# Batch 0 feature path: every x tile given its own buffer and loaded ahead, with the copy, square, scale and sum steps reordered on all engines

A Trainium2 kernel in raw Bass, reviewed for correctness before it was run.

## The reference

~~~python
import numpy as np
import jax
import jax.numpy as jnp
def _softmax(x, axis=-1):
    return jax.nn.softmax(x, axis=axis)
def _gelu(x):
    return jax.nn.gelu(x, approximate=True)
def _silu(x):
    return jax.nn.silu(x)
def _sigmoid(x):
    return jax.nn.sigmoid(x)
def _layernorm(x, axis=-1, eps=1e-05):
    m = jnp.mean(x, axis=axis, keepdims=True)
    v = jnp.var(x, axis=axis, keepdims=True)
    return (x - m) / jnp.sqrt(v + eps)
def _scatter_add(tgt, idx, src, axis=0):
    return tgt.at[idx].add(src)
def _segment_sum(src, seg, n):
    return jax.ops.segment_sum(src, seg, n)
kernel_name = 'mk_cond_resid_d2_seqx_r2_c152d2'
def setup_inputs(seed: int=0):
    np.random.seed(seed)
    _w = jnp.asarray
    def _rec_inputs():
        import jax
        import jax.numpy as jnp
        _rk = jax.random.key(seed)
        x = 8.748e-05 + 1 * jax.random.normal(jax.random.fold_in(_rk, 1), (4, 1024, 1024), jnp.float32)
        _lenS = 1024 - jax.random.randint(jax.random.fold_in(_rk, 7), (4,), 0, max(1, 1024 // 4) + 1, jnp.int32)
        _lenS2 = 1024 - jax.random.randint(jax.random.fold_in(_rk, 8), (4,), 0, max(1, 1024 // 4) + 1, jnp.int32)
        fside_BxSx1_0 = -0.00499425 + 1.0058 * jax.random.normal(jax.random.fold_in(_rk, 11), (4, 1024, 1), jnp.float32)
        cond_2048 = 0.00513981 + 1.0024 * jax.random.normal(jax.random.fold_in(_rk, 12), (4, 1024), jnp.float32)
        return (x, fside_BxSx1_0, cond_2048)
    x, fside_BxSx1_0, cond_2048 = _rec_inputs()
    def _L0_cond_setup():
        import jax, jax.numpy as jnp
        import numpy as np
        G, N, K = (16, 1024, 10240)
        key = jax.random.key(seed)
        k1, k2, k3 = jax.random.split(key, 3)
        return {'emb_s': jax.random.normal(k1, (G, N, 1), dtype=jnp.float32), 'emb_t': jax.random.normal(k2, (G, 1, N), dtype=jnp.float32), 'attention_weights': jax.random.normal(k3, (G, N, N), dtype=jnp.float32), 'k': K}
    _L0_cond_all = _L0_cond_setup()
    _L0_cond_in = {k: v for k, v in _L0_cond_all.items() if k in ()}
    del _L0_cond_all
    def _L1_cond_setup():
        import jax, jax.numpy as jnp
        import numpy as np
        HEADS = 16
        EPS = 1e-06
        def _rms_norm(x, g):
            xf = x.astype(jnp.float32)
            y = xf * jax.lax.rsqrt(jnp.mean(xf * xf, axis=-1, keepdims=True) + EPS)
            return y.astype(x.dtype) * g
        key = jax.random.key(seed)
        ks = jax.random.split(key, 6)
        b, n, dim, emb_dim = (4, 1024, 1024, 1024)
        d_head = dim // HEADS
        return {'x': jax.random.normal(ks[0], (b, n, dim), jnp.float32), 'emb': jax.random.normal(ks[1], (b, 1, emb_dim), jnp.float32), 'W_emb': jax.random.normal(ks[2], (emb_dim, 2 * dim), jnp.float32) * emb_dim ** (-0.5), 'b_emb': jnp.zeros((2 * dim,), jnp.float32), 'g_norm': jnp.ones((dim,), jnp.float32), 'W_qkv': jax.random.normal(ks[3], (dim, 3 * dim), jnp.float32) * dim ** (-0.5), 'g_q': jnp.ones((d_head,), jnp.float32), 'g_k': jnp.ones((d_head,), jnp.float32), 'W_out': jax.random.normal(ks[4], (dim, dim), jnp.float32) * dim ** (-0.5)}
    _L1_cond_all = _L1_cond_setup()
    _L1_cond_in = {k: v for k, v in _L1_cond_all.items() if k in ('W_emb', 'b_emb', 'g_norm', 'W_qkv', 'g_q', 'g_k', 'W_out')}
    del _L1_cond_all
    return {'x': x, 'fside_BxSx1_0': fside_BxSx1_0, 'cond_2048': cond_2048, 'L1_cond_W_emb': _L1_cond_in['W_emb'], 'L1_cond_b_emb': _L1_cond_in['b_emb'], 'L1_cond_g_norm': _L1_cond_in['g_norm'], 'L1_cond_W_qkv': _L1_cond_in['W_qkv'], 'L1_cond_g_q': _L1_cond_in['g_q'], 'L1_cond_g_k': _L1_cond_in['g_k'], 'L1_cond_W_out': _L1_cond_in['W_out']}
def reference(x, fside_BxSx1_0, cond_2048, L1_cond_W_emb, L1_cond_b_emb, L1_cond_g_norm, L1_cond_W_qkv, L1_cond_g_q, L1_cond_g_k, L1_cond_W_out):
    import jax
    import jax.numpy as jnp
    def _L0_cond_ref(emb_s, emb_t, attention_weights, k):
        import jax, jax.numpy as jnp
        import numpy as np
        G, N, K = (16, 1024, 10240)
        g, n = (emb_s.shape[0], emb_s.shape[1])
        adj = emb_s * emb_t
        att = jax.nn.softmax(attention_weights, axis=-1) * (1.0 / np.sqrt(n).astype(np.float32))
        adj = adj * att
        diag = jnp.arange(n)
        adj = adj.at[:, diag, diag].set(-jnp.inf)
        flat = adj.reshape(g, n * n)
        _, idx = jax.lax.top_k(flat, k)
        rows = jnp.arange(g)[:, None]
        out = jnp.zeros((g, n * n), dtype=adj.dtype).at[rows, idx].set(1.0)
        return out.reshape(g, n, n)
    def _L1_cond_ref(x, emb, W_emb, b_emb, g_norm, W_qkv, g_q, g_k, W_out):
        import jax, jax.numpy as jnp
        import numpy as np
        HEADS = 16
        EPS = 1e-06
        def _rms_norm(x, g):
            xf = x.astype(jnp.float32)
            y = xf * jax.lax.rsqrt(jnp.mean(xf * xf, axis=-1, keepdims=True) + EPS)
            return y.astype(x.dtype) * g
        b, n, dim = x.shape
        h = HEADS
        d = dim // h
        scale_shift = emb @ W_emb + b_emb
        scale, shift = jnp.split(scale_shift, 2, axis=-1)
        xn = _rms_norm(x, g_norm) * (1.0 + scale) + shift
        qkv = xn @ W_qkv
        qkv = qkv.reshape(b, n, 3, h, d)
        q, k, v = jnp.moveaxis(qkv, 2, 0)
        q = jnp.swapaxes(q, 1, 2)
        k = jnp.swapaxes(k, 1, 2)
        v = jnp.swapaxes(v, 1, 2)
        q = _rms_norm(q, g_q)
        k = _rms_norm(k, g_k)
        logits = jnp.einsum('bhqd,bhkd->bhqk', q, k) * d ** (-0.5)
        attn = jax.nn.softmax(logits, axis=-1)
        o = jnp.einsum('bhqk,bhkd->bhqd', attn, v)
        o = jnp.swapaxes(o, 1, 2).reshape(b, n, dim)
        return o + o @ W_out
    x = x + _L0_cond_ref(fside_BxSx1_0, cond_2048[:, None, :], x, 10240)
    x = x + _L1_cond_ref(x, cond_2048[:, None, :], L1_cond_W_emb, L1_cond_b_emb, L1_cond_g_norm, L1_cond_W_qkv, L1_cond_g_q, L1_cond_g_k, L1_cond_W_out)
    return x
_drawn_inputs = setup_inputs
def setup_inputs(seed=0):
    import zlib
    import numpy as np
    out = dict(_drawn_inputs(seed))
    spreads = {'L1_cond_b_emb': (0.0, 0.1),
     'L1_cond_g_norm': (1.0, 0.6),
     'L1_cond_g_q': (1.0, 0.6),
     'L1_cond_g_k': (1.0, 0.6)}
    factors = {}
    for name, (base, spread) in spreads.items():
        noise = np.random.default_rng([zlib.crc32(name.encode()), seed]).standard_normal(out[name].shape)
        drawn = base * np.exp(spread * noise) if base else spread * noise
        out[name] = jnp.asarray(drawn.astype(out[name].dtype))
    for name, factor in factors.items():
        out[name] = (out[name] * factor).astype(out[name].dtype)
    return out
~~~

## The kernel before

This version passed the check below.

Parts that the change does not touch are left out, as marked.

~~~python
from contextlib import ExitStack
import concourse.bass as bass
from concourse import mybir
F32 = mybir.dt.float32
F32R = mybir.dt.float32r
BF16 = mybir.dt.bfloat16
I32 = mybir.dt.int32
U8 = mybir.dt.uint8
ALU = mybir.AluOpType
ACT = mybir.ActivationFunctionType
AX = mybir.AxisListType.X
P = 128
LOWEST = -3.4028234663852886e38
SIGN = -2147483648
def wait(e, sem, value):
    if not isinstance(value, int) or value > 0:
        e.wait_ge(sem, value)
def wait_apart(e, sem, value, passed):
    e.wait_ge(sem, value)
    if not isinstance(value, int):
        e.sem_inc(passed, 1)
def cond_block(nc, x, s_in, cond, w_emb, b_emb, g_norm, w_qkv, g_q, g_k, w_out, out, ctx):
    B, N, D = x.shape
    T = N // P
    KT = D // P
    DH = g_q.shape[0]
    HEADS = D // DH
    PAIRS = HEADS // 2
    TOPK = 10240
    STEPS = 32
    WARM = 8
    WIDE = 256
    SHARE = 7 * (N // 2)
    EPS = 1e-6
    HALF = N // 2
    CHUNK = T * N // 4
    NC = B * KT
    assert T == 8 and KT == 8 and PAIRS == 8 and HALF == 512 and DH == 64
    def sem(name):
        return ctx.enter_context(nc.semaphore(name))
    def sb(name, shape, dt=F32):
        return ctx.enter_context(nc.sbuf_tensor(name, shape, dt))
    inner = ExitStack()
    wo_low = inner.enter_context(nc.sbuf_tensor("wo_low", [P, KT, N], F32R))
# ... lines 45 to 52 left out
    last_low = inner.enter_context(nc.sbuf_tensor("last_low", [P, N], F32R))
    piece_high = inner.enter_context(nc.sbuf_tensor("piece_high", [P, HALF], F32R))
# ... lines 55 to 80 left out
    xh = inner.enter_context(nc.sbuf_tensor("xh", [P, KT, N], F32R))
    xl = inner.enter_context(nc.sbuf_tensor("xl", [P, 2, KT, P], F32R))
    heads_t = inner.enter_context(nc.sbuf_tensor("heads_t", [P, N], F32))
    ph = inner.enter_context(nc.sbuf_tensor("ph", [P, 3, N], F32R))
    pl = inner.enter_context(nc.sbuf_tensor("pl", [P, 3, N], F32R))
    wl = inner.enter_context(nc.sbuf_tensor("wl", [P, KT, 3, P], F32R))
    vh = inner.enter_context(nc.sbuf_tensor("vh", [P, 2, T, 2, DH + 1], F32R))
    vl = inner.enter_context(nc.sbuf_tensor("vl", [P, 2, T, 2, DH + 1], F32R))
    sB0 = inner.enter_context(nc.sbuf_tensor("sB0", [P, 4, N], F32R))
    sA0 = inner.enter_context(nc.sbuf_tensor("sA0", [P, 4, N], F32R))
    sB1 = inner.enter_context(nc.sbuf_tensor("sB1", [P, 4, N], F32R))
    sA1 = inner.enter_context(nc.sbuf_tensor("sA1", [P, 4, N], F32R))
# ... lines 93 to 95 left out
    wemb_v = inner.enter_context(nc.sbuf_tensor("wemb", [P, KT, 2 * N], F32))
    inner.enter_context(nc.sbuf_tensor("below_wf", [P, N], F32))
    wf = inner.enter_context(nc.sbuf_tensor("wf", [P, KT, 3, P], F32))
    vhf = inner.enter_context(nc.sbuf_tensor("vhf", [P, 2, T, 2, DH + 1], F32))
    inner.enter_context(nc.sbuf_tensor("below_wo", [P, 2 * T * 2 * (DH + 1)], F32))
    wo = [inner.enter_context(nc.sbuf_tensor(f"wo{r}", [P, KT, N], F32)) for r in range(2)]
    inner.close()
    inner = ExitStack()
    inner.enter_context(nc.sbuf_tensor("below_heads", [P, KT * N + 2 * KT * P], F32))
    heads_r = inner.enter_context(nc.sbuf_tensor("heads_r", [P, N], F32R))
    inner.enter_context(nc.sbuf_tensor("below_wo_high", [P, 14 * N + 3 * KT * P + 4 * T * 2 * (DH + 1)], F32))
    wo_high = inner.enter_context(nc.sbuf_tensor("wo_high", [P, KT, N], F32R))
    inner.close()
    inner = ExitStack()
    xhf = inner.enter_context(nc.sbuf_tensor("xhf", [P, KT, N], F32))
    x67 = inner.enter_context(nc.sbuf_tensor("x67", [P, 2, N], F32))
    inner.enter_context(nc.sbuf_tensor("below_xtmp", [P, N], F32))
    xtmp = inner.enter_context(nc.sbuf_tensor("xtmp", [P, 6, HALF], F32))
    pf = inner.enter_context(nc.sbuf_tensor("pf", [P, 3, N], F32))
    inner.close()
    inner = ExitStack()
    inner.enter_context(nc.sbuf_tensor("below_xlo", [P, KT * N + 3 * N], F32))
    xlo = inner.enter_context(nc.sbuf_tensor("xlo", [P, 6, HALF], F32R))
    inner.enter_context(nc.sbuf_tensor("below_xlo2", [P, 2 * N], F32))
    xlo2 = inner.enter_context(nc.sbuf_tensor("xlo2", [P, 2, HALF], F32R))
    inner.close()
    sb("below_x", [P, 2 * KT * N + N + 3 * KT * P + 4 * T * 2 * (DH + 1)])
    xin, xr, eqm, scn = [], [], [], []
    for r in range(2):
        xin.append(sb(f"xin{r}", [P, 2, N]))
        xr.append(sb(f"xr{r}", [P, 4, N]))
        eqm.append(sb(f"eqm{r}", [P, N]))
        scn.append(sb(f"scn{r}", [P, N]))
    def side(b):
        return b % 2 if b else 1
    spare = scn[1]
    def x_at(b, t):
        return x67[:, t - 6, :] if t >= 6 else xin[side(b)][:, t % 2, :]
    def low_at(k):
        return xlo[:, k, :] if k < 6 else xlo2[:, k - 6, :]
    def full_at(k):
        return xtmp[:, k, :] if k < 6 else pf[:, 2, (k - 6) * HALF:(k - 5) * HALF]
    def tri(b):
        return scn[side(b)][:, 3 * P:4 * P]
    params = spare[0:NC + 24, 0:P]
    gqk = spare[:, 2 * P:3 * P].rearrange("p (a d) -> p a d", a=2)
    w_full, w_high, w_low = (a[:].rearrange("p k s c -> p (k s c)") for a in (wf, wh, wl))
    tb = otok[:].rearrange("p t c -> p (t c)")
    mask = xr[1][:].rearrange("p a n -> p (a n)").bitcast(BF16)
    ones = stage[:].rearrange("p a n -> p (a n)").bitcast(BF16)[:, 0:HALF]
    whole_cuts = [0, 3072, 5632, 7168, T * N]
    part_cuts = [0, 2048, 3584, T * N - SHARE]
    def cuts_of(z):
        return whole_cuts if z in (0, STEPS) else part_cuts
    def masks_before(z):
        return 0 if z == 0 else len(whole_cuts) - 1 + (z - 1) * (len(part_cuts) - 1)
    first_equal = xr[0][:].rearrange("p a n -> p (a n)").bitcast(BF16)
    first_above = eqm[0][:].bitcast(BF16).rearrange("p (r n) -> p r n", r=2)
    first_rank = eqm[1]
    first_junk = xin[0][:].rearrange("p a n -> p (a n)").bitcast(BF16).rearrange("p (r n) -> p r n", r=2)
    ident_b = scn[0][:].bitcast(BF16)[:, 0:P]
    cond_rows = pf[0:B, 0:2, :]
    xres, yout = pf[:, 0, :], pf[:, 1, :]
    pst = ctx.enter_context(nc.psum_tensor("pst", [P, 4, HALF], F32))
    ppv = ctx.enter_context(nc.psum_tensor("ppv", [P, 2, HALF], F32))
    pax = ctx.enter_context(nc.psum_tensor("pax", [P, 2, HALF], F32))
    paxr = pax[:].bitcast(F32R)
    d_par, d_wemb, d_gqk, d_s, d_tb, d_w, d_wo = (
        sem(n) for n in ("d_par", "d_wemb", "d_gqk", "d_s", "d_tb", "d_w", "d_wo"))
    d_key = [sem(f"d_key{t}") for t in range(T)]
    d_xin = [sem(f"d_xin{t}") for t in range(2)]
    d_x67 = [sem(f"d_x67{t}") for t in range(2)]
    d_x1 = [sem(f"d_x1{t}") for t in range(2)]
    d_res = [sem(f"d_res{t}") for t in range(2)]
    d_y = [sem(f"d_y{t}") for t in range(2)]
    c_pool, c_cst, c_par, c_parT, c_cnd, c_rows, c_cndT = (
        sem(n) for n in ("c_pool", "c_cst", "c_par", "c_parT", "c_cnd", "c_rows", "c_cndT"))
    k_max, k_key, k_exp, k_diag = sem("k_max"), sem("k_key"), sem("k_exp"), sem("k_diag")
# ... lines 174 to 195 left out
    oT_scr = nc.dram_tensor("oT_scr", [D, N], F32, kind="Internal").ap()
    xl_scr = nc.dram_tensor("xl_scr", [T, P, KT * P], F32, kind="Internal").ap()
    xl_parts = xl_scr.rearrange("t p (k c) -> p t k c", k=KT)
    w_scr = nc.dram_tensor("w_scr", [PAIRS, P, 2, KT * 3 * P], F32, kind="Internal").ap()
    wo_high_scr = nc.dram_tensor("wo_high_scr", [P, KT, N], F32, kind="Internal").ap()
    wo_scr = nc.dram_tensor("wo_scr", [P, KT, N], F32, kind="Internal").ap()
# ... lines 202 to 221 left out
    CST = 2
    PIECES = 2 * KT
# ... lines 224 to 236 left out
    class Sync:
        def __init__(self, e):
            self.e = e
        def setup(self):
# ... lines 241 to 253 left out
            e.wait_ge(o_wi, 1)
            e.dma_start(wo_scr, wo[0][:]).then_inc(d_wos, 16)
        def load_keys(self, b):
            e = self.e
# ... lines 258 to 265 left out
        def full_w(self, n):
            wait(self.e, d_wst, 32 * n)
            for s in range(3):
                self.e.dma_start(wf[:, :, s, :], wqkv_v[:, :, s, n, :]).then_inc(d_w, 16)
# ... lines 270 to 289 left out
        def search_alone(self, b):
            pass
        def x_tile(self, b, t):
            s = d_xin[t % 2] if t < 6 else d_x67[t % 2]
            self.e.dma_start(x_at(b, t), x_v[b, :, t, :]).then_inc(s, 16)
        def keep_tile(self, b, t):
            e = self.e
            e.wait_ge(f_x1, T * b + t + 1)
            e.dma_start(out_v[b, :, t, :], x_at(b, t)).then_inc(d_x1[t % 2], 16)
        def next_tile(self, b, t):
            e = self.e
            e.wait_ge(d_x1[t % 2], 16 * (T // 2 * b + t // 2 + 1))
            e.wait_ge(f_xr, T * b + t + 1)
            self.x_tile(b, t + 2)
        def boundary(self, ob, fb, kb):
            e = self.e
            if ob is not None:
                e.wait_ge(t_pv, CST + T * 2 * PAIRS * (ob + 1))
            if fb is not None:
                self.x_tile(fb, 0)
                self.x_tile(fb, 1)
            if ob is not None:
                for j in range(2):
                    e.wait_ge(d_x1[j], 16 * (T // 2) * (ob + 1))
                for c in range(2):
                    self.residual(ob, 0, c)
                e.wait_ge(t_tk, 2 * PAIRS * (ob + 1))
                self.heads_tile(ob, 5)
            for t in range(T):
                if fb is not None:
                    self.keep_tile(fb, t)
                if ob is not None:
                    for q in ([0, 1], [2, 3], [4], [5], [6], [7], [8], [9])[t]:
                        self.store_half(ob, q)
                if fb is not None and t < 4:
                    self.next_tile(fb, t)
                if fb is not None and t == 0:
                    wait(e, c_cnd, int(ob is None))
                    self.x_tile(fb, 6)
                    self.x_tile(fb, 7)
                if kb is not None:
                    self.key_tile(kb, t)
                if fb is not None and t == 6:
                    self.store_low(fb, 0)
            if ob is not None:
                e.wait_ge(o_mm, 2 * T * ob + 10)
                self.heads_tile(ob, 6)
            if kb is not None:
                e.wait_ge(f_sq, T * (fb + 1))
                self.cond_row(kb)
            for q in range(10, 2 * T):
                if q == 11 and fb is not None:
# ... lines 342 to 367 left out
        def pair(self, b, i, par, search, prep, first):
# ... lines 369 to 379 left out
            if not first:
                for h in range(2):
                    e.wait_ge(t_oe, 2 * (gp - 1) + h + 1)
                    e.dma_start(oT_pairs[:, i - 1, h * HALF:(h + 1) * HALF],
                                ostg[:, h * HALF:(h + 1) * HALF]).then_inc(d_ost, 16)
            if prep:
                for t in range(3, T):
# ... lines 387 to 394 left out
            else:
                e.wait_ge(t_pv, CST + 2 * T * gp)
                e.wait_ge(d_wos, 16)
                if b == B - 1:
                    e.wait_ge(d_wh, 16 * PIECES)
# ... lines 400 to 406 left out
        def pieces(self, b, i):
            e = self.e
            if i == 0:
                e.wait_ge(f_x1, T * B)
                e.wait_ge(d_wos, 16)
                e.dma_start(keys[:], wo_scr).then_inc(d_wk, 16)
            for slot in range(3):
# ... lines 414 to 422 left out
    class Pool:
# ... lines 424 to 469 left out
        def search_alone(self, b):
            pass
        def feature_scale(self, b, t):
            e, n = self.e, T * b + t
            e.wait_ge(f_sq, n + 1)
# ... lines 475 to 480 left out
            e.tensor_tensor(low_at(k), full_at(k), xh[:, k, cols].bitcast(F32), ALU.subtract).then_inc(f_lo, 1)
        def boundary(self, ob, fb, kb):
            e = self.e
            if fb is None:
                return
            gp = PAIRS * fb
            if ob is not None:
                e.wait_ge(t_pv, CST + T * 2 * PAIRS * fb)
                e.memset(tri(fb), 1.0).then_inc(c_tri, 1)
                e.wait_ge(c_tri, 2 * fb - 1)
                e.affine_select(out=tri(fb), in_=tri(fb), compare_op=ALU.is_gt, fill=0.0, base=0,
                                pattern=[[1, P]], channel_multiplier=-1).then_inc(c_tri, 1)
            for t in range(4):
                self.feature_scale(fb, t)
            for k in range(KT):
                self.feature_low(fb, 0, k)
                if k == 3:
                    self.feature_scale(fb, 4)
            self.feature_scale(fb, 5)
            self.prep_tile(gp, 0, fb % 2)
            self.feature_scale(fb, 6)
            self.prep_tile(gp, 1, fb % 2)
            self.feature_scale(fb, 7)
            self.prep_scale(gp, 2)
            for k in range(2):
                self.feature_low(fb, 1, k)
            self.prep_scale(gp, 3)
            for k in range(2, KT):
                self.feature_low(fb, 1, k)
            self.prep_parts(gp, 2, fb % 2)
            self.prep_parts(gp, 3, fb % 2)
            for t in range(4, T):
                self.prep_tile(gp, t, fb % 2)
            if kb is not None:
                for t in range(T):
                    self.keys_tile(kb, t)
            if fb == 0:
                for c in range(3):
# ... lines 519 to 543 left out
        def prep_parts(self, gp, t, par, alone=True):
            e, u = self.e, T * gp + t
            st, qk, v = stage, qkn[:, t % 2, 0:4], qkn[:, t % 2, 4:6]
            wait(e, a_tr, u)
            e.wait_ge(a_rs, 3 * u + 3)
            e.tensor_copy(st[:, 0:2, 0:DH], qk[:, 0:2, :])
# ... lines 550 to 605 left out
    class Scalar:
        def __init__(self, e):
            self.e = e
        def setup(self):
# ... lines 610 to 612 left out
            e.wait_ge(c_pool, 3)
            e.activation(carry[:], half4[:, 0:1], ACT.Copy).then_inc(t_ex, CST)
            e.wait_ge(c_par, 1)
            e.activation(paramsT[:], pax[:, 0, 0:NC + 24], ACT.Copy).then_inc(c_parT, 1)
            for c in range(3):
                self.split_w(0, c)
        def split_w(self, n, c):
            e, cols = self.e, slice(c * N, (c + 1) * N)
            e.wait_ge(d_w, 48 * (n + 1))
            e.activation(w_high[:, cols], w_full[:, cols], ACT.Copy).then_inc(w_h, 1)
        def keys_tile(self, b, t):
            e, k = self.e, T * b + t
# ... lines 625 to 627 left out
        def search_alone(self, b):
            e = self.e
            kv = keys[:].rearrange("p t n -> p (t n)")
            for z in range(1, STEPS):
                e.wait_ge(y_up, 7 * z)
                e.activation(mask[:, T * N - SHARE:], kv[:, T * N - SHARE:], ACT.Sign, scale=-1.0, bias=thr_f,
                             accum_out=cnt[:, 0:1]).then_inc(y_act, 1)
            e.wait_ge(c_cnd, 1)
            e.activation(cond_rows[:, 0, :], pst[0:B, 2:4, :].rearrange("b a n -> b (a n)"), ACT.Copy)
            e.activation(cond_rows[:, 1, :], ppv[0:B, :, :].rearrange("b a n -> b (a n)"), ACT.Copy).then_inc(c_rows, 1)
        def feature_squares(self, b, t):
            e = self.e
            if b == 0:
                e.wait_ge(f_sum, t + 1)
                e.activation(x_at(0, t), pst[:, 2 * (t % 2):2 * (t % 2) + 2, :].rearrange("p a n -> p (a n)"),
                             ACT.Copy).then_inc(f_x1, 1)
            e.wait_ge(f_x1, T * b + t + 1)
            e.activation(tb, x_at(b, t), ACT.Square, accum_out=ssx[:, t:t + 1]).then_inc(f_sq, 1)
        def feature_rows(self, b, t):
            e = self.e
            if t >= 4:
                e.wait_ge(f_xt, 2 * KT * b + KT)
            e.wait_ge(f_rs, 2 * (T * b + t) + 2)
            e.activation(xr[side(b)][:, t % 4, :], x_at(b, t), ACT.Copy,
                         scale=rsx[:, t:t + 1]).then_inc(f_xr, 1)
        def feature_columns(self, b, g, k):
            e = self.e
            e.wait_ge(f_xt, 2 * KT * b + KT * g + k + 1)
            e.activation(xh[:, k, g * HALF:(g + 1) * HALF], ppv[:, k % 2, :], ACT.Identity,
                         scale=gain[:, k, bass.ds(b, 1)], bias=gain[:, KT + k, bass.ds(b, 1)])
            if g:
# ... lines 659 to 662 left out
        def piece_high(self, n):
# ... lines 664 to 666 left out
            e.wait_ge(d_wk, 16)
            wait(e, p_l, n)
            wait(e, d_wh, 16 * n)
            e.activation(piece_high[:], piece(n), ACT.Copy).then_inc(p_h, 1)
        def heads_round(self, b, t):
            e = self.e
            if t < 4:
                e.wait_ge(d_oe, 16 * (b + 1))
            else:
                e.wait_ge(d_oin[t % 2], 16 * (2 * b + t // 2 - 1))
                e.wait_ge(o_mm, 2 * T * b + 2 * (t - 3))
            e.activation(heads_high[:, :, (t % 4) * P:(t % 4 + 1) * P], heads_full(t), ACT.Copy).then_inc(h_h, 1)
        def boundary(self, ob, fb, kb):
            e = self.e
            if ob is not None:
                for h in range(2):
                    self.out_rows(PAIRS * ob + PAIRS - 1, h, fb is None)
            if fb is None:
                for t in range(4, T):
                    self.heads_round(ob, t)
                return
            gp, par = PAIRS * fb, fb % 2
            if ob is None:
                e.wait_ge(d_wos, 16)
                e.activation(ident_b, ident, ACT.Copy).then_inc(f_idb, 1)
                for c in range(4):
                    e.wait_ge(f_dve, c + 1)
                    wait(e, f_tie, c - 1)
                    e.activation(first_junk[:, c % 2, :], first_equal[:, c * CHUNK:(c + 1) * CHUNK], ACT.Copy,
                                 accum_out=cnt[:, 4 + c:5 + c]).then_inc(f_tie, 1)
                self.feature_squares(fb, 0)
            for t in range(4):
                if ob is not None:
                    self.feature_squares(fb, t)
                elif t < 3:
                    self.feature_squares(fb, t + 1)
                self.feature_rows(fb, t)
            if ob is None:
                e.wait_ge(c_cndT, 2)
            for k in range(KT):
                self.feature_columns(fb, 0, k)
                if k == 3:
                    self.feature_squares(fb, 4)
            self.feature_rows(fb, 4)
            self.feature_squares(fb, 5)
            self.feature_rows(fb, 5)
            self.prep_tile(gp, par, 0, True)
            self.feature_squares(fb, 6)
            self.prep_tile(gp, par, 1, True)
            self.feature_rows(fb, 6)
            self.feature_squares(fb, 7)
            self.feature_rows(fb, 7)
            self.prep_tile(gp, par, 2, True)
            self.prep_tile(gp, par, 3, True)
            if ob is not None:
                e.wait_ge(o_mm, 2 * T * ob + 8)
            for k in range(KT):
                self.feature_columns(fb, 1, k)
            for j in range(2):
                e.wait_ge(d_x1[j], 16 * (T // 2) * (fb + 1))
            if ob is None:
                e.wait_ge(d_wos, 16)
            self.stack_tile(gp, par, 0)
            self.stack_tile(gp, par, 1)
            self.rows_below(gp, par)
            if kb is not None:
                self.keys_tile(kb, 0)
                self.keys_tile(kb, 1)
            for t in range(4, T):
                self.prep_tile(gp, par, t, True)
# ... lines 737 to 751 left out
        def search_tot(self, z, bank=0):
            e = self.e
            e.wait_ge(z_sum, z + 1)
            wait(e, z_up, 3 * z)
            e.activation(tot4[:], pax[:, bank, 6 * DH:6 * DH + 4], ACT.Copy, accum_out=tot[:]).then_inc(z_tot, 1)
        def prep_tile(self, gp, par, t, alone=False, z=None):
            e, u = self.e, T * gp + t
            bank = qkv_bank(alone, t)
            e.wait_ge(a_qkv, u + 1)
            if z is not None:
                self.search_tot(z)
            wait(e, a_ss, u)
            e.activation(sq[:, :, 0:DH], bank[:, 0:4 * DH].rearrange("p (h d) -> p h d", h=4), ACT.Square,
                         scale=DH ** -0.5).then_inc(a_sq, 1)
            vp, qp = bank[:, 4 * DH:6 * DH].rearrange("p (h d) -> p h d", h=2), qkn[:, t % 2].rearrange("p h d -> p (h d)")
            if not alone:
                e.activation(vh[:, par, t, :, 0:DH], vp, ACT.Copy)
            wait(e, a_lo, u - 1)
            if alone:
                wait(e, a_vs, T * (gp // PAIRS) + t - 1)
                e.activation(qp, bank[:, 0:6 * DH], ACT.Copy).then_inc(a_qk, 1)
                e.activation(vh[:, par, t, :, 0:DH], vp, ACT.Copy).then_inc(a_v, 1)
            else:
                e.activation(qp[:, 0:4 * DH], bank[:, 0:4 * DH], ACT.Copy).then_inc(a_qk, 1)
        def stack_tile(self, gp, par, t):
            e, u = self.e, T * gp + t
# ... lines 778 to 781 left out
            e.activation(sA[par][0:DH, 2:4, cols], src[DH:P, 2:4, :], ACT.Copy)
            e.activation(sA[par][0:DH, 0:2, cols], src[0:DH, 0:2, :], ACT.Copy).then_inc(a_ev, 1)
        def max_row(self, gp, par, hh, alone=False):
            e = self.e
            e.wait_ge(m_row, 2 * gp + hh + 1)
            e.activation(sA[par][DH:DH + 1, hh, :],
                         row_banks(hh, alone)[DH:DH + 1, :, :].rearrange("p a b -> p (a b)"), ACT.Copy).then_inc(m_ev, 1)
        def exp(self, gp, hh, kt, b=None):
            e, w = self.e, T * (2 * gp + hh) + kt
# ... lines 791 to 796 left out
            if b and w % 3 == 1:
                for c in range(2):
                    e.wait_ge(d_y[c], 16 * T * b)
            e.activation(pf[:, w % 3, :], src, ACT.Exp, scale=DH ** -0.5).then_inc(t_ex, 1)
        def out_move(self, gp, hh, stored):
            e, g = self.e, 2 * gp + hh
# ... lines 803 to 805 left out
            e.activation(evicted(hh)[0:DH + 1, :], ppv[0:DH + 1, :, :].rearrange("p a b -> p (a b)"),
                         ACT.Copy).then_inc(t_mv, 1)
        def out_rows(self, gp, h, rounded=False):
            e = self.e
            e.wait_ge(t_ot, 2 * gp + h + 1)
            if rounded:
                e.activation(last_high[:, h * HALF:(h + 1) * HALF], pax[:, 1, :], ACT.Copy)
            e.activation(ostg[:, h * HALF:(h + 1) * HALF], pax[:, 1, :], ACT.Copy).then_inc(t_oe, 1)
        def pair(self, b, i, par, search, prep, first):
            e, gp = self.e, PAIRS * b + i
# ... lines 816 to 874 left out
    class Vector:
# ... lines 876 to 887 left out
        def conditioning(self):
            e = self.e
            e.wait_ge(c_cnd, 2)
            e.wait_ge(c_parT, 1)
            bias = paramsT[:, NC:NC + 16].unsqueeze(2).broadcast_to([P, 16, B])
            e.tensor_tensor(gain[:], pax[:, 1, 0:16 * B].rearrange("p (k b) -> p k b", b=B), bias,
                            ALU.add).then_inc(c_cndT, 1)
            e.wait_ge(c_cndT, 1)
            g = paramsT[:, NC + 16:NC + 24].unsqueeze(2).broadcast_to([P, KT, B])
            e.scalar_tensor_tensor(gain[:, 0:KT, :], gain[:, 0:KT, :], 1.0, g, ALU.add, ALU.mult).then_inc(c_cndT, 1)
        def keys_first(self, b, t):
            e, k, c = self.e, T * b + t, slice(t, t + 1)
            e.wait_ge(d_key[t], 16 * (b + 1))
# ... lines 901 to 939 left out
        def search_alone(self, b):
# ... lines 941 to 943 left out
            for z in range(STEPS):
# ... lines 945 to 956 left out
                e.wait_ge(y_up, n + 4)
                wait(e, y_act, z)
                e.tensor_copy(state[:], ahead[:, 0, :])
                e.wait_ge(y_sum, z + 1)
                e.tensor_reduce(tot[:], pst[:, 0, 0:WIDE], axis=AX, op=ALU.add).then_inc(y_up, 1)
                e.wait_ge(y_up, n + 5)
                e.tensor_scalar(acc[:], tot[:], float(2 * (N * N - TOPK) + 1 - (P * SHARE if z else 0)), None,
# ... lines 964 to 971 left out
        def search_last(self, kv):
# ... lines 973 to 993 left out
            e.wait_ge(y_sum, STEPS + 1)
            e.tensor_reduce(tot[:], pst[:, 0, 0:WIDE], axis=AX, op=ALU.add).then_inc(y_up, 1)
            e.wait_ge(y_up, n + 9)
            e.tensor_scalar(acc[:], tot[:], float(2 * (N * N - TOPK) + 1), None, ALU.is_le)
# ... lines 998 to 1024 left out
        def boundary(self, ob, fb, kb):
# ... lines 1026 to 1052 left out
                self.ties(fb, 0)
                self.normalise(PAIRS * ob + PAIRS - 1, 1)
                for c in range(1, 4):
                    self.ties(fb, c)
                self.ranks(fb)
            for t in range(T if ob is not None else 0):
                if t == T - 1:
                    self.prep_sums(gp, 0)
                self.finalise_tile(fb, t)
                for q in ([0, 1], [2, 3], [4], [5], [6], [7], [8], [])[t]:
                    self.add_half(ob, q)
            if ob is None:
                self.prep_sums(gp, 0)
            self.add_half(ob, 9)
            self.prep_sums(gp, 1)
            if kb is not None:
                self.keys_first(kb, 0)
            self.add_half(ob, 10)
            self.prep_sums(gp, 2)
            if kb is not None:
                self.keys_first(kb, 1)
            self.prep_sums(gp, 3)
            if kb is not None:
                for t in range(2, T):
                    self.keys_first(kb, t)
            self.add_half(ob, 11)
            if kb is not None:
                self.keys_last(kb, 0)
                self.keys_last(kb, 1)
            for t in range(4, T):
                self.prep_sums(gp, t)
                if kb is not None:
                    for k in ([2], [3, 4], [5, 6], [7])[t - 4]:
                        self.keys_last(kb, k)
                if t == 6:
                    self.add_half(ob, 12)
# ... lines 1089 to 1098 left out
        def first_masks(self):
            e = self.e
            e.wait_ge(d_wos, 16)
            kv = keys[:].rearrange("p t n -> p (t n)")
            for c in range(4):
                cols = slice(c * CHUNK, (c + 1) * CHUNK)
                e.tensor_scalar(first_equal[:, cols], kv[:, cols], thr_f, None, ALU.is_equal).then_inc(f_dve, 1)
        def first_scan(self, t):
            e, equal = self.e, first_equal[:, t * N:(t + 1) * N]
            if t > 0:
                e.tensor_copy(carry[:], first_rank[:, N - 1:N]).then_inc(f_step, 1)
            else:
                e.memset(carry[:], 0.0).then_inc(f_step, 1)
            wait(e, f_sum, t - 1)
            e.tensor_scalar(first_above[:, t % 2, :], keys[:, t, :], thr_f, None, ALU.is_gt).then_inc(f_step, 1)
            e.wait_ge(f_dve, 4 if t == 0 else F_STEPS + 4 * (t - T))
# ... lines 1115 to 1120 left out
        def finalise_tile(self, b, t):
# ... lines 1122 to 1124 left out
            else:
                e.memset(carry[:], 0.0).then_inc(f_dve, 1)
            wait(e, f_x1, T * b + t)
            e.tensor_scalar(eqm[r][:], keys[:, t, :], thr_f, None, ALU.is_equal).then_inc(f_dve, 1)
            e.wait_ge(f_dve, n + 2)
# ... lines 1130 to 1132 left out
            if t < 6:
                e.wait_ge(d_xin[t % 2], 16 * (3 * b + t // 2 + 1))
            else:
                e.wait_ge(d_x67[t % 2], 16 * (b + 1))
# ... lines 1137 to 1139 left out
            e.wait_ge(f_x1m, T * (b - 1) + t + 1)
            e.tensor_tensor(x_at(b, t), x_at(b, t), eqm[r][:], ALU.add).then_inc(f_x1, 1)
        def add_half(self, b, q):
            if b is None:
# ... lines 1144 to 1146 left out
            e.wait_ge(d_res[c], 16 * (T * b + t + 1))
            wait(e, d_y[c], 16 * (T * b + t))
            cols = slice(c * HALF, (c + 1) * HALF)
            e.tensor_tensor(yout[:, cols], pst[:, q % 4, :], xres[:, cols], ALU.add).then_inc(o_add, 1)
        def prep_sums(self, gp, t):
            e, u = self.e, T * gp + t
            e.wait_ge(a_sq, u + 1)
            if u == 0:
                e.wait_ge(c_eps, 1)
            wait(e, a_rs, 3 * u - 5)
            e.tensor_reduce(ss[:, 4 * (t % 2):4 * (t % 2) + 4], sq[:], axis=AX, op=ALU.add).then_inc(a_ss, 1)
        def value_low(self, gp, par, t):
# ... lines 1159 to 1219 left out
    class Tensor:
# ... lines 1221 to 1230 left out
        def search_alone(self, b):
# ... lines 1232 to 1254 left out
            for j in range(2 * KT):
                i = e.transpose(pax[:, 1, j * B:(j + 1) * B], rows[:, j * P:(j + 1) * P], ident[0:B, 0:B])
            i.then_inc(c_cnd, 1)
        def conditioning(self, k, half):
            e = self.e
# ... lines 1260 to 1264 left out
            if k == KT - 1 and half:
                i.then_inc(c_cnd, 1)
        def last_head(self, ob, fb):
            e, gp = self.e, PAIRS * ob + PAIRS - 1
# ... lines 1269 to 1287 left out
        def boundary(self, ob, fb, kb):
# ... lines 1289 to 1293 left out
            if fb is None:
                for q in range(3, 2 * T):
                    self.project(ob, q)
                return
            gp, par = PAIRS * fb, fb % 2
            if ob is None:
                for t in range(5):
                    self.first_sum(t)
            for q in range(3, 8):
                self.project(ob, q)
            self.features(fb, 0, ob, 8)
            if ob is None:
                self.first_sum(6)
            self.project(ob, 9)
            self.prep_tile(gp, 0, True)
            if ob is None:
                self.first_sum(7)
            self.prep_tile(gp, 1, True)
            self.project(ob, 10)
            self.transpose_tile(gp, 0)
            self.prep_tile(gp, 2, True)
            self.prep_tile(gp, 3, True)
            self.project(ob, 12, 0, 2)
            self.features(fb, 1, ob, 11)
            self.project(ob, 12, 2, 5)
            self.transpose_tile(gp, 1)
            self.prep_tile(gp, 4, True)
            self.transpose_tile(gp, 2)
            self.prep_tile(gp, 5, True)
# ... lines 1323 to 1343 left out
        def before(self, b):
# ... lines 1345 to 1347 left out
            else:
                e.wait_ge(f_dve, F_STEPS * b + 4)
            wait(e, c_tri, 2 * b)
            e.matmul(ppv[:, 0, 0:4], tri(b), cnt[:, 4:8], start=True, stop=True)
            e.matmul(ppv[:, 0, 4:8], allp[:], cnt[:, 4:8], start=True, stop=True).then_inc(f_tri, 1)
        def features(self, b, g, ob, q):
            e = self.e
            e.wait_ge(f_xr, T * b + 4 * g + 4)
            if g:
                e.wait_ge(a_v, T * PAIRS * b + 4)
            for k in range(KT):
                n = 2 * KT * b + KT * g + k
                if k > 1 or g:
                    e.wait_ge(f_ev, n - 1)
                for j in range(4):
                    i = e.transpose(ppv[:, k % 2, j * P:(j + 1) * P], xr[side(b)][:, j, k * P:(k + 1) * P], ident)
                i.then_inc(f_xt, 1)
                self.project(ob, q, k, k + 1)
                if ob is None and g == 0 and k == 3:
                    self.first_sum(5)
        def first_sum(self, t):
            e = self.e
            if t < 6:
                e.wait_ge(d_xin[t % 2], 16 * (t // 2 + 1))
            else:
                e.wait_ge(d_x67[t % 2], 16)
            wait(e, f_x1, t - 1)
            e.wait_ge(f_idb, 1)
            for c in range(2):
                cols, to = slice(c * HALF, (c + 1) * HALF), pst[:, 2 * (t % 2) + c, :]
                e.matmul(to, ident, x_at(0, t)[:, cols], start=True, stop=False, skip_group_check=True)
            e.wait_ge(f_dve, F_STEPS + 4 * (t + 1 - T))
            for c in range(2):
                cols, to = slice(c * HALF, (c + 1) * HALF), pst[:, 2 * (t % 2) + c, :]
                e.matmul(to, ident_b, first_above[:, t % 2, cols], start=False, stop=False, skip_group_check=True)
                i = e.matmul(to, ident_b, first_equal[:, t * N:(t + 1) * N][:, cols], start=False, stop=True,
                             skip_group_check=True)
            i.then_inc(f_sum, 1)
        def project(self, b, q, lo=0, hi=KT):
            if b is None:
# ... lines 1388 to 1496 left out
        def values(self, gp, par, hh, kt, between=lambda: None, begun=lambda: None):
            e, w = self.e, T * (2 * gp + hh) + kt
            if kt == 0:
                if gp % PAIRS:
                    e.wait_ge(a_v, T * (gp + 1))
                else:
                    e.wait_ge(a_vs, T * (gp // PAIRS + 1))
                e.wait_ge(c_one, gp // PAIRS + 1 + (gp % PAIRS > 0 or gp == 0))
                if hh:
                    e.wait_ge(t_mv, 2 * gp + 1)
# ... lines 1507 to 1613 left out
    F_STEPS = 8 + 4 * T
# ... lines 1615 to 1618 left out
    f_x1m = sem("f_x1m")
    def batch(s, b, search, fb, kb):
        for i in range(PAIRS):
            s.pair(b, i, (i + b) % 2, search, i < PAIRS - 1, i == 0)
# ... lines 1623 to 1646 left out
NAMES = ["x", "fside_BxSx1_0", "cond_2048", "L1_cond_W_emb", "L1_cond_b_emb", "L1_cond_g_norm",
         "L1_cond_W_qkv", "L1_cond_g_q", "L1_cond_g_k", "L1_cond_W_out"]
def kernel(**inputs):
# ... lines 1650 to 1654 left out
    for name in NAMES:
        a = np.ascontiguousarray(inputs[name])
        arrays[f"in_{name}"] = a
        args.append(nc.dram_tensor(f"in_{name}", a.shape, mybir.dt.from_np(a.dtype), kind="ExternalInput").ap())
    args.append(nc.dram_tensor("out_x", arrays["in_x"].shape, F32, kind="ExternalOutput").ap())
# ... lines 1660 to 1664 left out
~~~

## The change

For the first batch, x tiles 0 to 5 stop cycling through two slots. Tiles 2 and 3 go to `xin[0]`, tiles 4 and 5 to the first two rows of `pf`, and all loads are issued as soon as the memory under them is free, instead of after a store and a rescale. The tie-count scratch moves to `heads_t` and `ostg` to free `xin[0]`. The PSUM copy is split out of `feature_squares` so that Scalar, Pool, Tensor and Vector can run sums, squares, scales and the next batch's first key work earlier, which shortens the first boundary.

~~~diff
--- before.py
+++ after.py
@@ -129,9 +129,13 @@
     def side(b):
         return b % 2 if b else 1
     spare = scn[1]
     def x_at(b, t):
-        return x67[:, t - 6, :] if t >= 6 else xin[side(b)][:, t % 2, :]
+        if t >= 6:
+            return x67[:, t - 6, :]
+        if b or t < 2:
+            return xin[side(b)][:, t % 2, :]
+        return xin[0][:, t - 2, :] if t < 4 else pf[:, t - 4, :]
     def low_at(k):
         return xlo[:, k, :] if k < 6 else xlo2[:, k - 6, :]
     def full_at(k):
         return xtmp[:, k, :] if k < 6 else pf[:, 2, (k - 6) * HALF:(k - 5) * HALF]
@@ -151,9 +155,9 @@
         return 0 if z == 0 else len(whole_cuts) - 1 + (z - 1) * (len(part_cuts) - 1)
     first_equal = xr[0][:].rearrange("p a n -> p (a n)").bitcast(BF16)
     first_above = eqm[0][:].bitcast(BF16).rearrange("p (r n) -> p r n", r=2)
     first_rank = eqm[1]
-    first_junk = xin[0][:].rearrange("p a n -> p (a n)").bitcast(BF16).rearrange("p (r n) -> p r n", r=2)
+    first_junk = [heads_t[:].bitcast(BF16), ostg[:].bitcast(BF16)]
     ident_b = scn[0][:].bitcast(BF16)[:, 0:P]
     cond_rows = pf[0:B, 0:2, :]
     xres, yout = pf[:, 0, :], pf[:, 1, :]
     pst = ctx.enter_context(nc.psum_tensor("pst", [P, 4, HALF], F32))
@@ -307,8 +311,18 @@
                 e.wait_ge(t_pv, CST + T * 2 * PAIRS * (ob + 1))
             if fb is not None:
                 self.x_tile(fb, 0)
                 self.x_tile(fb, 1)
+            if fb == 0:
+                e.wait_ge(d_wos, 16)
+                self.x_tile(0, 2)
+                self.x_tile(0, 3)
+                e.wait_ge(c_cnd, 1)
+                self.x_tile(0, 6)
+                self.x_tile(0, 7)
+                e.wait_ge(c_cnd, 2)
+                self.x_tile(0, 4)
+                self.x_tile(0, 5)
             if ob is not None:
                 for j in range(2):
                     e.wait_ge(d_x1[j], 16 * (T // 2) * (ob + 1))
                 for c in range(2):
@@ -320,12 +334,11 @@
                     self.keep_tile(fb, t)
                 if ob is not None:
                     for q in ([0, 1], [2, 3], [4], [5], [6], [7], [8], [9])[t]:
                         self.store_half(ob, q)
-                if fb is not None and t < 4:
+                if fb and t < 4:
                     self.next_tile(fb, t)
-                if fb is not None and t == 0:
-                    wait(e, c_cnd, int(ob is None))
+                if fb and t == 0:
                     self.x_tile(fb, 6)
                     self.x_tile(fb, 7)
                 if kb is not None:
                     self.key_tile(kb, t)
@@ -489,19 +502,20 @@
                 e.memset(tri(fb), 1.0).then_inc(c_tri, 1)
                 e.wait_ge(c_tri, 2 * fb - 1)
                 e.affine_select(out=tri(fb), in_=tri(fb), compare_op=ALU.is_gt, fill=0.0, base=0,
                                 pattern=[[1, P]], channel_multiplier=-1).then_inc(c_tri, 1)
-            for t in range(4):
+            for t in range(5 if ob is None else 4):
                 self.feature_scale(fb, t)
             for k in range(KT):
                 self.feature_low(fb, 0, k)
-                if k == 3:
-                    self.feature_scale(fb, 4)
-            self.feature_scale(fb, 5)
+                if k == (5 if ob is None else 3):
+                    self.feature_scale(fb, 5 if ob is None else 4)
+            self.feature_scale(fb, 6 if ob is None else 5)
             self.prep_tile(gp, 0, fb % 2)
-            self.feature_scale(fb, 6)
+            self.feature_scale(fb, 7 if ob is None else 6)
             self.prep_tile(gp, 1, fb % 2)
-            self.feature_scale(fb, 7)
+            if ob is not None:
+                self.feature_scale(fb, 7)
             self.prep_scale(gp, 2)
             for k in range(2):
                 self.feature_low(fb, 1, k)
             self.prep_scale(gp, 3)
@@ -636,14 +650,15 @@
             e.activation(cond_rows[:, 0, :], pst[0:B, 2:4, :].rearrange("b a n -> b (a n)"), ACT.Copy)
             e.activation(cond_rows[:, 1, :], ppv[0:B, :, :].rearrange("b a n -> b (a n)"), ACT.Copy).then_inc(c_rows, 1)
         def feature_squares(self, b, t):
             e = self.e
-            if b == 0:
-                e.wait_ge(f_sum, t + 1)
-                e.activation(x_at(0, t), pst[:, 2 * (t % 2):2 * (t % 2) + 2, :].rearrange("p a n -> p (a n)"),
-                             ACT.Copy).then_inc(f_x1, 1)
             e.wait_ge(f_x1, T * b + t + 1)
             e.activation(tb, x_at(b, t), ACT.Square, accum_out=ssx[:, t:t + 1]).then_inc(f_sq, 1)
+        def first_copy(self, t):
+            e = self.e
+            e.wait_ge(f_sum, t + 1)
+            e.activation(x_at(0, t), pst[:, 2 * (t % 2):2 * (t % 2) + 2, :].rearrange("p a n -> p (a n)"),
+                         ACT.Copy).then_inc(f_x1, 1)
         def feature_rows(self, b, t):
             e = self.e
             if t >= 4:
                 e.wait_ge(f_xt, 2 * KT * b + KT)
@@ -691,32 +706,49 @@
                 e.activation(ident_b, ident, ACT.Copy).then_inc(f_idb, 1)
                 for c in range(4):
                     e.wait_ge(f_dve, c + 1)
                     wait(e, f_tie, c - 1)
-                    e.activation(first_junk[:, c % 2, :], first_equal[:, c * CHUNK:(c + 1) * CHUNK], ACT.Copy,
+                    e.activation(first_junk[c % 2], first_equal[:, c * CHUNK:(c + 1) * CHUNK], ACT.Copy,
                                  accum_out=cnt[:, 4 + c:5 + c]).then_inc(f_tie, 1)
+                self.first_copy(0)
                 self.feature_squares(fb, 0)
-            for t in range(4):
-                if ob is not None:
+                for t in range(4):
+                    self.first_copy(t + 1)
+                    self.feature_rows(fb, t)
+                    self.feature_squares(fb, t + 1)
+                e.wait_ge(c_cndT, 2)
+                for k in range(KT):
+                    self.feature_columns(fb, 0, k)
+                    if k == 3:
+                        self.first_copy(5)
+                        self.feature_squares(fb, 5)
+                self.feature_rows(fb, 4)
+                self.first_copy(6)
+                self.feature_squares(fb, 6)
+                self.feature_rows(fb, 5)
+                self.first_copy(7)
+                self.feature_squares(fb, 7)
+                self.prep_tile(gp, par, 0, True)
+                self.feature_rows(fb, 6)
+                self.feature_rows(fb, 7)
+                self.prep_tile(gp, par, 1, True)
+            else:
+                for t in range(4):
                     self.feature_squares(fb, t)
-                elif t < 3:
-                    self.feature_squares(fb, t + 1)
-                self.feature_rows(fb, t)
-            if ob is None:
-                e.wait_ge(c_cndT, 2)
-            for k in range(KT):
-                self.feature_columns(fb, 0, k)
-                if k == 3:
-                    self.feature_squares(fb, 4)
-            self.feature_rows(fb, 4)
-            self.feature_squares(fb, 5)
-            self.feature_rows(fb, 5)
-            self.prep_tile(gp, par, 0, True)
-            self.feature_squares(fb, 6)
-            self.prep_tile(gp, par, 1, True)
-            self.feature_rows(fb, 6)
-            self.feature_squares(fb, 7)
-            self.feature_rows(fb, 7)
+                    self.feature_rows(fb, t)
+                for k in range(KT):
+                    self.feature_columns(fb, 0, k)
+                    if k == 3:
+                        self.feature_squares(fb, 4)
+                self.feature_rows(fb, 4)
+                self.feature_squares(fb, 5)
+                self.feature_rows(fb, 5)
+                self.prep_tile(gp, par, 0, True)
+                self.feature_squares(fb, 6)
+                self.prep_tile(gp, par, 1, True)
+                self.feature_rows(fb, 6)
+                self.feature_squares(fb, 7)
+                self.feature_rows(fb, 7)
             self.prep_tile(gp, par, 2, True)
             self.prep_tile(gp, par, 3, True)
             if ob is not None:
                 e.wait_ge(o_mm, 2 * T * ob + 8)
@@ -1061,16 +1093,18 @@
                 self.finalise_tile(fb, t)
                 for q in ([0, 1], [2, 3], [4], [5], [6], [7], [8], [])[t]:
                     self.add_half(ob, q)
             if ob is None:
+                self.keys_first(kb, 0)
+                self.keys_first(kb, 1)
                 self.prep_sums(gp, 0)
             self.add_half(ob, 9)
             self.prep_sums(gp, 1)
-            if kb is not None:
+            if kb is not None and ob is not None:
                 self.keys_first(kb, 0)
             self.add_half(ob, 10)
             self.prep_sums(gp, 2)
-            if kb is not None:
+            if kb is not None and ob is not None:
                 self.keys_first(kb, 1)
             self.prep_sums(gp, 3)
             if kb is not None:
                 for t in range(2, T):
@@ -1302,13 +1336,11 @@
             for q in range(3, 8):
                 self.project(ob, q)
             self.features(fb, 0, ob, 8)
             if ob is None:
-                self.first_sum(6)
+                self.first_sum(7)
             self.project(ob, 9)
             self.prep_tile(gp, 0, True)
-            if ob is None:
-                self.first_sum(7)
             self.prep_tile(gp, 1, True)
             self.project(ob, 10)
             self.transpose_tile(gp, 0)
             self.prep_tile(gp, 2, True)
@@ -1362,14 +1394,14 @@
                 for j in range(4):
                     i = e.transpose(ppv[:, k % 2, j * P:(j + 1) * P], xr[side(b)][:, j, k * P:(k + 1) * P], ident)
                 i.then_inc(f_xt, 1)
                 self.project(ob, q, k, k + 1)
-                if ob is None and g == 0 and k == 3:
-                    self.first_sum(5)
+                if ob is None and g == 0 and k in (1, 5):
+                    self.first_sum(5 + k // 4)
         def first_sum(self, t):
             e = self.e
             if t < 6:
-                e.wait_ge(d_xin[t % 2], 16 * (t // 2 + 1))
+                e.wait_ge(d_xin[t % 2], 16 * (2 if t < 4 else 3))
             else:
                 e.wait_ge(d_x67[t % 2], 16)
             wait(e, f_x1, t - 1)
             e.wait_ge(f_idb, 1)
~~~

## The check

The check is the build for the chip, then a run in the instruction-level simulator with its race detector on. The run must end, and the outputs must be finite and agree with the reference within bounds. The ways it can end:

A. it passes
B. a data race: two accesses to the same memory (SBUF, PSUM or DRAM) that nothing orders, a PSUM bank conflict among them
C. a semaphore race: a wait that different increments can meet, or an increment or clear that is not ordered with a wait and can change what the wait sees
D. deadlock or hang: instructions wait on each other for ever, whether the build finds the cycle, the simulator stops, or the run times out
E. NaN or inf turns up in an output or on the way
F. wrong values: finite, but they differ from the reference by more than the check allows
G. a read of memory that was never written or still holds another tile's data, or an access out of bounds
H. the build refuses the kernel: no space, an operand or instruction that the hardware rules do not allow, or a check of the builder such as low-precision accumulation
I. the chip stops the program with an error

## The review, before the run

**Load semaphores for batch 0 (least trusted).** Tiles 0, 2 and 4 all increment `d_xin[0]` by 16; tiles 1, 3 and 5 all increment `d_xin[1]`. Before, tile 2 was issued only after `next_tile` had waited on `d_x1` and `f_xr`. Each increment was therefore ordered behind the wait for the previous one.

Now Sync issues 0 and 1, waits `d_wos`, and issues 2 and 3. After `e.wait_ge(c_cnd, 2)` it issues 4 and 5. Sync never waits on `d_xin` in between.

`first_sum` waits `16 * (2 if t < 4 else 3)`. The 48 for tiles 4 and 5 is the full total and is unambiguous. The 32 for tiles 0 to 3 is the full total only if tile 4 (or 5) cannot yet have incremented.

`c_cnd` reaches 2 on the last transpose of Tensor's `search_alone`, which precedes `first_sum(0)` in Tensor's program. Tile 4 can therefore be in flight or landed when Tensor waits for 32. The visible waits on `d_xin` are only in `first_sum` and `finalise_tile`, so nothing orders the landing of tiles 0 and 2 before the issue of tile 4.

The value 32 can be met by 0+2, 0+4 or 2+4, or by partial counts of all three. The Trainium skill's page "DMA: Bandwidth & Descriptors" says that DMAs in flight on one semaphore can fill each other's count, and that one queue does not order completions. In time, tiles 0 to 3 probably land during the long search, so values should be right. A detector that goes by ordering would still object. The rest of the visible code keeps to the strict rule: `d_key[t]` per tile, two `d_x67`, and totals only on `d_x1`.

**`d_x1`.** Four stores per semaphore are now in flight for batch 0. The visible waits for that batch are for 64 (`16 * (T // 2) * (fb + 1)`), which is all of them. Safe.

**Reused memory.**
- `xin[0]` lies over `wo[0]`, and the loads wait `d_wos` first. Its next use as `sB0` follows Scalar's `d_x1` waits. Other writers of `sB0` are not shown, but later batches have the same alias between `xin[side]` and `sB[par]`.
- `x67` lies over `wemb` at 8N to 10N and waits `c_cnd` 1, as before.
- `pf[:, 0:2]` lies over `wemb` at 14N to 16N and holds `cond_rows`. `c_cnd` 2 follows the transposes that read those rows.
- `full_at` and `xlo2` use only `pf[:, 2]`, so they miss tiles 4 and 5.
- `heads_t` lies over `wemb` at 10N to 11N. Scalar waited `c_cnd` 1 in `search_alone` before writing it. A BF16 view of N floats is 2048 elements, equal to `CHUNK`. `ostg` appears to have the same size, and `wait(e, f_tie, c - 1)` guards reuse.

**Deadlock.**
- `first_sum(5)` follows k=1 and needs `f_x1` 4. Scalar's `first_copy(5)` comes after column 3. No cycle.
- `first_sum(6)` needs `f_x1` 5 and `first_sum(7)` needs 6; both come from earlier Scalar copies.
- Pool's `feature_scale(5)` after low k=5 needs six columns and `f_sq` 6, both issued before `feature_rows(5)`.
- `feature_rows(7)` needs Pool's scale 7. That follows Pool's `prep_tile(0)`, which needs Vector's `prep_sums(0)`. That now follows `keys_first` 0 and 1, whose key tiles need only `f_x1` 1 and 2 in the visible code.
- Sync's earlier wait for `c_cnd` 2 blocks nothing new, because it previously stopped at `f_x1` 1, which comes later.

**PSUM.** `first_sum(t)` waits `f_x1` at t-1, so banks `2*(t%2)` and the next are evacuated before reuse. The old order ran `prep_tile(0)` between sums 6 and 7 with no wait on its bank, so the projection banks lie outside `pst`.

**Same-engine scratch.** Each Square into `tb` waits for a `first_copy` issued after the previous Square. Safe.

**Numerics.** The operations and accumulation order of the sums are unchanged.

Chances: A 32, B 8, C 48, D 5, E 1, F 2, G 2, H 1, I 1.

Forecast: C

## The result

The version failed with a semaphore race.

~~~text
SemaphoreRace: PE (I-21387) waits for semaphore $115 d_xin0 >= 32, which can be met by SP (I-78) (incremented it to 16), SP (I-81) (incremented it to 32) and also by SP (I-81) (incremented it to 32), SP (I-87) (incremented it to 48): on hardware the wait may pass after either.
~~~

## The repair

A later version passed the same check. Against the failing version:

~~~diff
--- before.py
+++ after.py
@@ -162,18 +162,19 @@
     xres, yout = pf[:, 0, :], pf[:, 1, :]
     pst = ctx.enter_context(nc.psum_tensor("pst", [P, 4, HALF], F32))
     ppv = ctx.enter_context(nc.psum_tensor("ppv", [P, 2, HALF], F32))
     pax = ctx.enter_context(nc.psum_tensor("pax", [P, 2, HALF], F32))
     paxr = pax[:].bitcast(F32R)
     d_par, d_wemb, d_gqk, d_s, d_tb, d_w, d_wo = (
         sem(n) for n in ("d_par", "d_wemb", "d_gqk", "d_s", "d_tb", "d_w", "d_wo"))
     d_key = [sem(f"d_key{t}") for t in range(T)]
     d_xin = [sem(f"d_xin{t}") for t in range(2)]
+    d_x25 = [sem(f"d_x25{t}") for t in range(4)]
     d_x67 = [sem(f"d_x67{t}") for t in range(2)]
     d_x1 = [sem(f"d_x1{t}") for t in range(2)]
     d_res = [sem(f"d_res{t}") for t in range(2)]
     d_y = [sem(f"d_y{t}") for t in range(2)]
     c_pool, c_cst, c_par, c_parT, c_cnd, c_rows, c_cndT = (
         sem(n) for n in ("c_pool", "c_cst", "c_par", "c_parT", "c_cnd", "c_rows", "c_cndT"))
     k_max, k_key, k_exp, k_diag = sem("k_max"), sem("k_key"), sem("k_exp"), sem("k_diag")
     passed = sem("passed")
     y_mask, y_act, y_sum, y_up = sem("y_mask"), sem("y_act"), sem("y_sum"), sem("y_up")
@@ -288,19 +289,19 @@
         def store_low(self, b, g):
             e = self.e
             for k in range(KT):
                 e.wait_ge(f_lo, 2 * KT * b + KT * g + k + 1)
                 e.dma_start(xl_parts[:, 4 * g:4 * g + 4, k, :],
                             low_at(k).bitcast(F32).rearrange("p (t c) -> p t c", t=4)).then_inc(d_xst, 16)
         def search_alone(self, b):
             pass
         def x_tile(self, b, t):
-            s = d_xin[t % 2] if t < 6 else d_x67[t % 2]
+            s = d_x67[t % 2] if t >= 6 else d_xin[t % 2] if b or t < 2 else d_x25[t - 2]
             self.e.dma_start(x_at(b, t), x_v[b, :, t, :]).then_inc(s, 16)
         def keep_tile(self, b, t):
             e = self.e
             e.wait_ge(f_x1, T * b + t + 1)
             e.dma_start(out_v[b, :, t, :], x_at(b, t)).then_inc(d_x1[t % 2], 16)
         def next_tile(self, b, t):
             e = self.e
             e.wait_ge(d_x1[t % 2], 16 * (T // 2 * b + t // 2 + 1))
             e.wait_ge(f_xr, T * b + t + 1)
@@ -1159,19 +1160,19 @@
             else:
                 e.memset(carry[:], 0.0).then_inc(f_dve, 1)
             wait(e, f_x1, T * b + t)
             e.tensor_scalar(eqm[r][:], keys[:, t, :], thr_f, None, ALU.is_equal).then_inc(f_dve, 1)
             e.wait_ge(f_dve, n + 2)
             e.tensor_tensor_scan(scn[r][:], eqm[r][:], eqm[r][:], carry[:], ALU.add, ALU.max).then_inc(f_dve, 1)
             e.wait_ge(f_dve, n + 3)
             e.scalar_tensor_tensor(eqm[r][:], scn[r][:], rank[:], eqm[r][:], ALU.is_le, ALU.mult).then_inc(f_dve, 1)
             if t < 6:
-                e.wait_ge(d_xin[t % 2], 16 * (3 * b + t // 2 + 1))
+                e.wait_ge(d_xin[t % 2], 16 * (3 * b + t // 2 - 1))
             else:
                 e.wait_ge(d_x67[t % 2], 16 * (b + 1))
             e.scalar_tensor_tensor(x_at(b, t), keys[:, t, :], thr_f, x_at(b, t),
                                    ALU.is_gt, ALU.add).then_inc(f_x1m, 1)
             e.wait_ge(f_dve, n + 4)
             e.wait_ge(f_x1m, T * (b - 1) + t + 1)
             e.tensor_tensor(x_at(b, t), x_at(b, t), eqm[r][:], ALU.add).then_inc(f_x1, 1)
         def add_half(self, b, q):
             if b is None:
@@ -1393,22 +1394,19 @@
                     e.wait_ge(f_ev, n - 1)
                 for j in range(4):
                     i = e.transpose(ppv[:, k % 2, j * P:(j + 1) * P], xr[side(b)][:, j, k * P:(k + 1) * P], ident)
                 i.then_inc(f_xt, 1)
                 self.project(ob, q, k, k + 1)
                 if ob is None and g == 0 and k in (1, 5):
                     self.first_sum(5 + k // 4)
         def first_sum(self, t):
             e = self.e
-            if t < 6:
-                e.wait_ge(d_xin[t % 2], 16 * (2 if t < 4 else 3))
-            else:
-                e.wait_ge(d_x67[t % 2], 16)
+            e.wait_ge(d_xin[t] if t < 2 else d_x25[t - 2] if t < 6 else d_x67[t - 6], 16)
             wait(e, f_x1, t - 1)
             e.wait_ge(f_idb, 1)
             for c in range(2):
                 cols, to = slice(c * HALF, (c + 1) * HALF), pst[:, 2 * (t % 2) + c, :]
                 e.matmul(to, ident, x_at(0, t)[:, cols], start=True, stop=False, skip_group_check=True)
             e.wait_ge(f_dve, F_STEPS + 4 * (t + 1 - T))
             for c in range(2):
                 cols, to = slice(c * HALF, (c + 1) * HALF), pst[:, 2 * (t % 2) + c, :]
                 e.matmul(to, ident_b, first_above[:, t % 2, cols], start=False, stop=False, skip_group_check=True)
~~~

## Which parts matter

Each of these was run through the same check:

- only the part of the repair at lines 171 to 171 (from `d_x67 = [sem(f"d_x67{t}") for t in range(2)]`) of the failing version: failed with a semaphore race, as before
- only the part of the repair at lines 1168 to 1168 (from `e.wait_ge(d_xin[t % 2], 16 * (3 * b + t // 2 + 1))`) of the failing version: failed with a semaphore race, as before
- the repair without its part at lines 297 to 297 (from `s = d_xin[t % 2] if t < 6 else d_x67[t % 2]`) of the failing version: failed with a semaphore race, as before
- the repair without its part at lines 1168 to 1168 (from `e.wait_ge(d_xin[t % 2], 16 * (3 * b + t // 2 + 1))`) of the failing version: deadlocked ("DeadlockException: Deadlock detected! / simulate(): machine quiescent with 65 timeline(s) still parked — deadlock: /   core 0 I-15286: parked on SemWait { wait: SyncWait { sync_type: semaphore, id: 115, ant_name: Some("d_xin0"), wait_mode: sem_ge_imm, wait_value: Some(64), wait_reg: None }, receive_overhead_ns: 7 }")
- the repair without its part at lines 1402 to 1405 (from `if t < 6:`) of the failing version: deadlocked ("DeadlockException: Deadlock detected! / simulate(): machine quiescent with 30 timeline(s) still parked — deadlock: /   core 0 I-13677: parked on SemWait { wait: SyncWait { sync_type: semaphore, id: 203, ant_name: Some("f_sum"), wait_mode: sem_ge_imm, wait_value: Some(1), wait_reg: None }, receive_overhead_ns: 7 }")

## Why

**The fault.** The change issues all batch 0 loads of x early, but tiles 0, 2 and 4 still increment the same semaphore. `x_tile` picks it with `s = d_xin[t % 2] if t < 6 else d_x67[t % 2]`. `first_sum` then waits `e.wait_ge(d_xin[t % 2], 16 * (2 if t < 4 else 3))`, which is 32 for tiles 0 to 3.

Counting Sync's new block from I-78 matches the message:

| Instruction | Action |
|---|---|
| I-78, I-79 | tiles 0 and 1 |
| I-80 | wait `d_wos` |
| I-81, I-82 | tiles 2 and 3 |
| I-83 | wait `c_cnd` 1 |
| I-84, I-85 | tiles 6 and 7 |
| I-86 | wait `c_cnd` 2 |
| I-87 | tile 4 |

The named instructions I-78, I-81 and I-87 are therefore tiles 0, 2 and 4, taking `d_xin0` to 16, 32 and 48.

Value 32 means "tiles 0 and 2 landed" only if tile 4 cannot yet count. The last wait before tile 4 is `e.wait_ge(c_cnd, 2)`. Both `c_cnd` increments are Tensor's and come from its search and conditioning code, ahead of `first_sum` in Tensor's program. I-87 may thus issue before Tensor reaches its wait. Tiles 2 and 4 then also make 32, which is the second pair in the message.

The earlier version was ordered. The wait on `d_xin` led to `f_sum`, the Scalar copy, `f_x1`, `keep_tile`, `d_x1` and only then `next_tile`. Turning `if fb is not None and t < 4:` into `if fb and t < 4:` removed that chain for batch 0.

**The repair.** It is one unit that gives each batch 0 tile its own semaphore.
- `d_x25` is declared. Declared alone, the race stays.
- `x_tile` sends batch 0 tiles 2 to 5 to `d_x25[t - 2]`. Without this line a semaphore race is reported again.
- `first_sum` waits for 16 on the tile's own semaphore. For tiles 6 and 7 this is the old wait, since `t - 6` equals `t % 2`.
- `finalise_tile` counts from a lower base. Batch 0 now adds 16 to each `d_xin` where it added 48, so the threshold falls by 32, to `16 * (3 * b + t // 2 - 1)`. Changed alone, the race stays.

The last two lines keep the counts matched, as two runs show.

*Without the `first_sum` part.* Sync's batch 0 code adds 16 to `d_xin0`. Later in Sync's boundary, `keep_tile` waits `f_x1`. The next increments come only in the following boundary. Tensor's `first_sum(0)` waits for 32, and Scalar's `first_copy(0)` waits behind it for `f_sum`. Scalar's copy is what would raise `f_x1` for Sync. The tool shows a parked wait on `f_sum` for 1; Vector's `first_scan(2)` waits for the same value, so the message does not say which of the two it is.

*Without the `finalise_tile` part.* In the boundary of batch 1, Sync issues tile 0, which brings `d_xin0` to 32, and then reaches `keep_tile(1, 0)`, which waits `f_x1` 9. Vector's `finalise_tile(1, 0)` waits for `16 * (3 + 0 + 1)` = 64 before it can give `f_x1` 9. Sync waits for Vector and Vector waits for Sync. The tool shows the wait for 64.

The repair cures the fault: each load wait in `first_sum` has a single load that can satisfy it. The new buffers for tiles 2 to 5, the moved scratch and the reordering on the engines are left as they were and passed with the repair, so they are not to blame.

**Not settled.** Both `first_sum(0)` and `first_sum(2)` wait for 32 on `d_xin0`; the message does not say which is I-21387. `d_xin1` has the same pattern with tiles 1, 3 and 5, but no message names it. Holding tile 4 back until tiles 0 and 2 have been waited for might also work; not run.

## On a chip

It could do harm. The Trainium skill's page "DMA: Bandwidth & Descriptors" says that DMAs in flight on one semaphore can fill each other's count, with stale data observed on trn2, so Tensor could sum a tile that has not fully landed. By the code, tile 4 is issued only after the conditioning work, so tiles 0 and 2 have probably landed by then; no chip run is shown.

## The review in hindsight

The review named the letter, the semaphore, the wait and the cause. The deciding step was to look for what orders tile 4 after Tensor's wait, and to find that `c_cnd` "precedes `first_sum(0)` in Tensor's program", so that nothing holds the third increment back. It then listed "0+2, 0+4 or 2+4" as ways to reach 32; the message prints the first and the last.

It also saw correctly that 48 is unambiguous because it is the full total, and that the old `next_tile` waits had supplied the order. The repaired version kept the buffers and engine orders in which the review found no fault, and it passed.

The one weakness is the weight left on a pass, 32 against 48. The argument that tiles 0 to 3 "probably land during the long search" concerns values and timing. The review itself had said that a detector going by ordering would object, and no line of code closed that objection.

## What to carry to other kernels

When loads are moved earlier and lose a wait between them, check every semaphore they share: a threshold below the total is sound only if later increments cannot start before the wait has passed, or before the loads that it counts have been waited for. A wait that the consumer's own engine satisfies earlier in its program does not provide that order. Give each load in flight its own semaphore, and then recompute every later threshold on the old one: in the runs above, leaving either wait at its old count ended in a deadlock.
